# A fourth weight staging slot, with the opening splits of weight chunks and rotary heads reordered across ScalarE, VectorE and GpSimd

A Trainium2 kernel in raw Bass, reviewed for correctness before it was run.

## The reference

~~~python
import numpy as np
import jax
import jax.numpy as jnp
def _softmax(x, axis=-1):
    return jax.nn.softmax(x, axis=axis)
def _gelu(x):
    return jax.nn.gelu(x, approximate=True)
def _silu(x):
    return jax.nn.silu(x)
def _sigmoid(x):
    return jax.nn.sigmoid(x)
def _layernorm(x, axis=-1, eps=1e-05):
    m = jnp.mean(x, axis=axis, keepdims=True)
    v = jnp.var(x, axis=axis, keepdims=True)
    return (x - m) / jnp.sqrt(v + eps)
def _scatter_add(tgt, idx, src, axis=0):
    return tgt.at[idx].add(src)
def _segment_sum(src, seg, n):
    return jax.ops.segment_sum(src, seg, n)
kernel_name = 'mk_seq_preln_d1_jaxref_r8_ccb9d7'
def setup_inputs(seed: int=0):
    np.random.seed(seed)
    _w = jnp.asarray
    def _L0_attn_setup():
        import jax, jax.numpy as jnp
        import numpy as np
        B, S, D = (2, 512, 256)
        H, HKV, DH = (16, 4, 128)
        CHUNK = 64
        GROUPS = H // HKV
        def _alibi_slopes(n_heads):
            i = jnp.arange(1, n_heads + 1, dtype=jnp.float32)
            return jnp.exp2(-8.0 * i / n_heads)
        def _rope(x):
            s, d = (x.shape[2], x.shape[3])
            inv_freq = 1.0 / 10000.0 ** (jnp.arange(0, d, 2, dtype=jnp.float32) / d)
            freqs = jnp.arange(s, dtype=jnp.float32)[:, None] * inv_freq[None, :]
            cos = jnp.concatenate([jnp.cos(freqs), jnp.cos(freqs)], axis=-1)
            sin = jnp.concatenate([jnp.sin(freqs), jnp.sin(freqs)], axis=-1)
            x1, x2 = (x[..., :d // 2], x[..., d // 2:])
            rot = jnp.concatenate([-x2, x1], axis=-1)
            return x * cos[None, None] + rot * sin[None, None]
        def _lightning_attn(q, k, v):
            b, h, s, dh = q.shape
            nc = s // CHUNK
            lam = _alibi_slopes(h)
            r = jnp.arange(CHUNK, dtype=jnp.float32)
            diff = r[:, None] - r[None, :]
            diag = jnp.where(diff >= 0, jnp.exp(-lam[:, None, None] * diff), 0.0)
            q_dec = jnp.exp(-lam[:, None] * (r + 1.0))
            k_dec = jnp.exp(-lam[:, None] * (CHUNK - 1.0 - r))
            blk = jnp.exp(-lam * CHUNK)
            qc = q.reshape(b, h, nc, CHUNK, dh).transpose(2, 0, 1, 3, 4)
            kc = k.reshape(b, h, nc, CHUNK, dh).transpose(2, 0, 1, 3, 4)
            vc = v.reshape(b, h, nc, CHUNK, dh).transpose(2, 0, 1, 3, 4)
            def step(kv, inp):
                qi, ki, vi = inp
                scores = jnp.einsum('bhid,bhjd->bhij', qi, ki) * diag[None]
                o_intra = jnp.einsum('bhij,bhje->bhie', scores, vi)
                o_inter = jnp.einsum('bhid,bhde->bhie', qi * q_dec[None, :, :, None], kv)
                kv = blk[None, :, None, None] * kv + jnp.einsum('bhjd,bhje->bhde', ki * k_dec[None, :, :, None], vi)
                return (kv, o_intra + o_inter)
            kv0 = jnp.zeros((b, h, dh, dh), q.dtype)
            _, o = jax.lax.scan(step, kv0, (qc, kc, vc))
            return o.transpose(1, 2, 0, 3, 4).reshape(b, h, s, dh)
        key = jax.random.key(seed)
        ks = jax.random.split(key, 5)
        sc = 0.02
        return {'x': jax.random.normal(ks[0], (B, S, D), jnp.float32), 'wq': jax.random.normal(ks[1], (H * DH, D), jnp.float32) * sc, 'wk': jax.random.normal(ks[2], (HKV * DH, D), jnp.float32) * sc, 'wv': jax.random.normal(ks[3], (HKV * DH, D), jnp.float32) * sc, 'wo': jax.random.normal(ks[4], (D, H * DH), jnp.float32) * sc}
    _L0_attn_in = _L0_attn_setup()
    def _L0_ffn_setup():
        import jax, jax.numpy as jnp
        import numpy as np
        B, S, D, H = (4, 256, 256, 1024)
        def fwht(x):
            orig_shape = x.shape
            n = orig_shape[-1]
            x = x.reshape(-1, n)
            h = 1
            while h < n:
                xb = x.reshape(-1, n // (2 * h), 2, h)
                a = xb[:, :, 0, :]
                b = xb[:, :, 1, :]
                x = jnp.stack([a + b, a - b], axis=2).reshape(-1, n)
                h *= 2
            scale = jnp.asarray(1.0 / np.sqrt(n), dtype=x.dtype)
            return (x * scale).reshape(orig_shape)
        key = jax.random.key(seed)
        kx, k1, k2, k3 = jax.random.split(key, 4)
        x = jax.random.normal(kx, (B, S, D), dtype=jnp.float32)
        W1 = jax.random.normal(k1, (H, D), dtype=jnp.float32) * (1.0 / np.sqrt(D))
        W2 = jax.random.normal(k2, (D, H), dtype=jnp.float32) * (1.0 / np.sqrt(H))
        W3 = jax.random.normal(k3, (H, D), dtype=jnp.float32) * (1.0 / np.sqrt(D))
        return {'x': x, 'W1': W1, 'W2': W2, 'W3': W3}
    _L0_ffn_in = _L0_ffn_setup()
    _d = {'L0_attn_x': _L0_attn_in['x'], 'L0_attn_wq': _L0_attn_in['wq'], 'L0_attn_wk': _L0_attn_in['wk'], 'L0_attn_wv': _L0_attn_in['wv'], 'L0_attn_wo': _L0_attn_in['wo'], 'L0_ffn_W1': _L0_ffn_in['W1'], 'L0_ffn_W2': _L0_ffn_in['W2'], 'L0_ffn_W3': _L0_ffn_in['W3']}
    _x0 = _d['L0_attn_x']
    _d['L0_attn_x'] = jax.random.normal(jax.random.fold_in(jax.random.key(seed), 1), (4, 256, 256), dtype=_x0.dtype)
    del _x0
    return _d
def reference(L0_attn_x, L0_attn_wq, L0_attn_wk, L0_attn_wv, L0_attn_wo, L0_ffn_W1, L0_ffn_W2, L0_ffn_W3):
    def _L0_attn_ref(x, wq, wk, wv, wo):
        import jax, jax.numpy as jnp
        import numpy as np
        B, S, D = (2, 512, 256)
        H, HKV, DH = (16, 4, 128)
        CHUNK = 64
        GROUPS = H // HKV
        def _alibi_slopes(n_heads):
            i = jnp.arange(1, n_heads + 1, dtype=jnp.float32)
            return jnp.exp2(-8.0 * i / n_heads)
        def _rope(x):
            s, d = (x.shape[2], x.shape[3])
            inv_freq = 1.0 / 10000.0 ** (jnp.arange(0, d, 2, dtype=jnp.float32) / d)
            freqs = jnp.arange(s, dtype=jnp.float32)[:, None] * inv_freq[None, :]
            cos = jnp.concatenate([jnp.cos(freqs), jnp.cos(freqs)], axis=-1)
            sin = jnp.concatenate([jnp.sin(freqs), jnp.sin(freqs)], axis=-1)
            x1, x2 = (x[..., :d // 2], x[..., d // 2:])
            rot = jnp.concatenate([-x2, x1], axis=-1)
            return x * cos[None, None] + rot * sin[None, None]
        def _lightning_attn(q, k, v):
            b, h, s, dh = q.shape
            nc = s // CHUNK
            lam = _alibi_slopes(h)
            r = jnp.arange(CHUNK, dtype=jnp.float32)
            diff = r[:, None] - r[None, :]
            diag = jnp.where(diff >= 0, jnp.exp(-lam[:, None, None] * diff), 0.0)
            q_dec = jnp.exp(-lam[:, None] * (r + 1.0))
            k_dec = jnp.exp(-lam[:, None] * (CHUNK - 1.0 - r))
            blk = jnp.exp(-lam * CHUNK)
            qc = q.reshape(b, h, nc, CHUNK, dh).transpose(2, 0, 1, 3, 4)
            kc = k.reshape(b, h, nc, CHUNK, dh).transpose(2, 0, 1, 3, 4)
            vc = v.reshape(b, h, nc, CHUNK, dh).transpose(2, 0, 1, 3, 4)
            def step(kv, inp):
                qi, ki, vi = inp
                scores = jnp.einsum('bhid,bhjd->bhij', qi, ki) * diag[None]
                o_intra = jnp.einsum('bhij,bhje->bhie', scores, vi)
                o_inter = jnp.einsum('bhid,bhde->bhie', qi * q_dec[None, :, :, None], kv)
                kv = blk[None, :, None, None] * kv + jnp.einsum('bhjd,bhje->bhde', ki * k_dec[None, :, :, None], vi)
                return (kv, o_intra + o_inter)
            kv0 = jnp.zeros((b, h, dh, dh), q.dtype)
            _, o = jax.lax.scan(step, kv0, (qc, kc, vc))
            return o.transpose(1, 2, 0, 3, 4).reshape(b, h, s, dh)
        b, s, _ = x.shape
        q = jnp.einsum('bsd,ed->bse', x, wq).reshape(b, s, H, DH).transpose(0, 2, 1, 3)
        k = jnp.einsum('bsd,ed->bse', x, wk).reshape(b, s, HKV, DH).transpose(0, 2, 1, 3)
        v = jnp.einsum('bsd,ed->bse', x, wv).reshape(b, s, HKV, DH).transpose(0, 2, 1, 3)
        q = _rope(q)
        k = _rope(k)
        k = jnp.repeat(k, GROUPS, axis=1)
        v = jnp.repeat(v, GROUPS, axis=1)
        o = _lightning_attn(q, k, v)
        o = o.transpose(0, 2, 1, 3).reshape(b, s, H * DH)
        return jnp.einsum('bse,de->bsd', o, wo)
    def _L0_ffn_ref(x, W1, W2, W3):
        import jax, jax.numpy as jnp
        import numpy as np
        B, S, D, H = (4, 256, 256, 1024)
        def fwht(x):
            orig_shape = x.shape
            n = orig_shape[-1]
            x = x.reshape(-1, n)
            h = 1
            while h < n:
                xb = x.reshape(-1, n // (2 * h), 2, h)
                a = xb[:, :, 0, :]
                b = xb[:, :, 1, :]
                x = jnp.stack([a + b, a - b], axis=2).reshape(-1, n)
                h *= 2
            scale = jnp.asarray(1.0 / np.sqrt(n), dtype=x.dtype)
            return (x * scale).reshape(orig_shape)
        up_gate = jnp.einsum('bsd,hd->bsh', x, W1)
        up_lin = jnp.einsum('bsd,hd->bsh', x, W3)
        hidden = jax.nn.silu(up_gate) * up_lin
        hidden = fwht(hidden)
        out = jnp.einsum('bsh,dh->bsd', hidden, W2)
        return out
    x = L0_attn_x
    x = x + _L0_attn_ref(_layernorm(x, axis=-1), L0_attn_wq, L0_attn_wk, L0_attn_wv, L0_attn_wo)
    x = x + _L0_ffn_ref(_layernorm(x, axis=-1), L0_ffn_W1, L0_ffn_W2, L0_ffn_W3)
    return x
_drawn_inputs = setup_inputs
def setup_inputs(seed=0):
    import zlib
    import numpy as np
    out = dict(_drawn_inputs(seed))
    spreads = {}
    factors = {}
    for name, (base, spread) in spreads.items():
        noise = np.random.default_rng([zlib.crc32(name.encode()), seed]).standard_normal(out[name].shape)
        drawn = base * np.exp(spread * noise) if base else spread * noise
        out[name] = jnp.asarray(drawn.astype(out[name].dtype))
    for name, factor in factors.items():
        out[name] = (out[name] * factor).astype(out[name].dtype)
    return out
~~~

## The kernel before

This version passed the check below.

Parts that the change does not touch are left out, as marked.

~~~python
from contextlib import ExitStack
import numpy as np
import concourse.bass as bass
from concourse import mybir
F32 = mybir.dt.float32
F32R = mybir.dt.float32r
ALU = mybir.AluOpType
ACT = mybir.ActivationFunctionType
P = 128
D = 256
KD = D // P
SEQ = 256
NSEQ = 4
HALVES = 2
TOK = NSEQ * SEQ // HALVES
BH = TOK // SEQ
TT = TOK // P
HEADS = 16
KVH = 4
PAIRS = HEADS // 2
PPG = PAIRS // KVH
HID = 1024
HT = HID // P
EPS = 1e-5
UNITS = HALVES * PAIRS
CH = 1024
AT_K, AT_V, AT_Q, AT_O = 0, CH, 2 * CH, 6 * CH
W_COLS = 10 * CH
AT_W2 = AT_K
AT_FF = AT_Q
CHUNKS = [("wv", 0, AT_V), ("wq", 0, AT_Q), ("wk", 0, AT_K), ("wq", 1, AT_Q + CH), ("wo", 0, AT_O),
          ("wq", 2, AT_Q + 2 * CH), ("wo", 1, AT_O + CH), ("wq", 3, AT_Q + 3 * CH), ("wo", 2, AT_O + 2 * CH),
          ("wo", 3, AT_O + 3 * CH),
          ("w1", 0, AT_FF), ("w3", 0, AT_FF + CH), ("w1", 1, AT_FF + 2 * CH), ("w3", 1, AT_FF + 3 * CH),
          ("w2", 0, AT_W2), ("w2", 1, AT_W2 + CH)]
CHUNK_NO = {(w, i): n for n, (w, i, _) in enumerate(CHUNKS)}
SLOTS = 3
FIRST_CHUNKS = 5
FIRST = ((2, 0, D), (1, 0, D), (1, D, 2 * D))
FIRST_OF = {n: at for n, _, at in FIRST}
WARM_FIRST, WARM_NEXT = 13, 1
LOW_ON_DVE = (0, 3, 5, 7)
START = [("X", 0, k) for k in range(KD)] + [("K", 0, 0), ("Q", 0, 0), ("Q", 0, 1), ("V", 0, 0), ("V", 0, 1), ("V", 0, 2), ("V", 0, 3), ("Q", 0, 2), ("Q", 0, 3)]
def queries(u):
    c, p = divmod(u + 2, PAIRS)
    return [("Q", c, 2 * p), ("Q", c, 2 * p + 1)] if u + 2 < UNITS else []
def key(u):
    c, p = divmod(u + 2, PAIRS)
    return [("K", c, p // PPG)] if u + 2 < UNITS and p % PPG == 0 else []
def values(u):
    return [("V", 1, t) for t in range(TT)] if u == PAIRS else []
def turned(u):
    c, p = divmod(u, PAIRS)
    return [("X", c + 1, k) for k in range(KD)] if p == PAIRS - 3 else []
def unit_chunk(u):
    if u < PAIRS:
        return FIRST_CHUNKS + u if FIRST_CHUNKS + u < CHUNK_NO[("w1", 0)] else None
    return {9: CHUNK_NO[("w1", 0)], 11: CHUNK_NO[("w3", 0)],
            12: CHUNK_NO[("w1", 1)], 13: CHUNK_NO[("w3", 1)]}.get(u)
LIN = START + [i for u in range(UNITS) for i in values(u)[:2] + queries(u) + values(u)[2:] + key(u) + turned(u)]
LIN_NO = {item: n for n, item in enumerate(LIN)}
ROPE = [i for i in LIN if i[0] in "KQ"]
ROPE_NO = {item: n for n, item in enumerate(ROPE)}
V_NO = {item: n for n, item in enumerate(i for i in LIN if i[0] == "V")}
X_NO = {item: n for n, item in enumerate(i for i in LIN if i[0] == "X")}
SUM_ON_DVE = (0, 1, 2, 3)
ROPE_LOW_ON_DVE = (0, 1, 2, 3)
S_FIRST0, S_SECOND, S_FIRST1 = range(3)
S_OF_SEQ = (S_FIRST0, S_FIRST1)
W2_TILES = 4
FIRST_UNIT = 4
def build(nc, x, wk, wv, wq, wo, w1, w3, w2, cos, sin, decay, ident, hadamard, out):
    dram = {"wk": wk, "wv": wv, "wq": wq, "wo": wo, "w1": w1, "w3": w3, "w2": w2}
    with ExitStack() as ctx:
        def sb(name, shape, dt=F32):
            return ctx.enter_context(nc.sbuf_tensor(name, shape, dt))
        def sem(name):
            return ctx.enter_context(nc.semaphore(name))
        w_hi = sb("w_hi", [P, W_COLS], F32R)
        w_lo = sb("w_lo", [P, W_COLS], F32R)
        w_raw = sb("w_raw", [P, SLOTS, CH])
        x_sb = sb("x_sb", [P, HALVES * TT, D])
        xn = sb("xn", [P, TT, D])
        xt_hi = sb("xt_hi", [P, KD, TOK], F32R)
        xt_lo = sb("xt_lo", [P, KD, TOK], F32R)
        k_hi = sb("k_hi", [P, 2, TOK], F32R)
        k_lo = sb("k_lo", [P, 2, TOK], F32R)
        v_hid = sb("v_hid", [P, 2, TT * KVH * P], F32R)
        q_hid = sb("q_hid", [P, 2, 2 * 2 * TOK], F32R)
        rope_a = sb("rope_a", [P, 2, TOK])
        rope_b = sb("rope_b", [P, 2, TOK])
        qk = sb("qk", [P, 2, TOK])
        p_hi = sb("p_hi", [P, 3, TOK], F32R)
        p_lo = sb("p_lo", [P, 3, TOK], F32R)
        o_hi = sb("o_hi", [P, BH, 2, SEQ], F32R)
        o_lo = sb("o_lo", [P, BH, 2, SEQ], F32R)
        cos_sb = sb("cos_sb", [P, SEQ])
        sin_sb = sb("sin_sb", [P, SEQ])
        decay_sb = sb("decay_sb", [P, HEADS, SEQ])
        ident_sb = sb("ident_sb", [P, P])
        had_raw = sb("had_raw", [P, P])
# ... lines 102 to 108 left out
        bank = [ctx.enter_context(nc.psum_tensor(f"bank{i}", [P, 512], F32)) for i in range(8)]
# ... lines 110 to 123 left out
        ident_loaded, tables_loaded = sem("ident_loaded"), sem("tables_loaded")
        first_loaded = [sem(f"first_loaded{i}") for i in range(len(FIRST))]
        first_hi, first_lo = sem("first_hi"), sem("first_lo")
        decay_loaded = [sem(f"decay_loaded{i}") for i in range(4)]
        had_loaded = sem("had_loaded")
        w_loaded = [sem(f"w_loaded{s}") for s in range(SLOTS)]
        stored, zeroed = sem("stored"), sem("zeroed")
        w_hi_done, had_done = sem("w_hi_done"), sem("had_done")
        w_lo_dve, w_lo_pool = sem("w_lo_dve"), sem("w_lo_pool")
        stats_done, mv_done, eps_done = sem("stats_done"), sem("mv_done"), sem("eps_done")
# ... lines 134 to 152 left out
        def wait_low_weights(engine, n):
            on_dve = sum(m <= n for m in LOW_ON_DVE)
            if n in LOW_ON_DVE:
                engine.wait_ge(w_lo_dve, on_dve)
            else:
                engine.wait_ge(w_lo_pool, n + 1 - on_dve)
        def wait_rope_sum(engine, r):
            on_dve = sum(m <= r for m in SUM_ON_DVE)
            if r in SUM_ON_DVE:
                engine.wait_ge(rope_sum_dve, on_dve)
            else:
                engine.wait_ge(rope_sum_pool, r + 1 - on_dve)
        def wait_rope_low(engine, r):
            on_dve = sum(m <= r for m in ROPE_LOW_ON_DVE)
            if r in ROPE_LOW_ON_DVE:
                engine.wait_ge(rope_lo_dve, on_dve)
            else:
                engine.wait_ge(rope_lo_pool, r + 1 - on_dve)
        def lin_bank(n):
            return bank[n] if n < len(bank) else bank[n % 2]
        def rope_dst(item):
            kind, _, n = item
            if kind == "K":
                return k_hi[:, n % 2, :], k_lo[:, n % 2, :]
            return q_hi[:, n // 2 % 2, n % 2, :], q_lo[:, n // 2 % 2, n % 2, :]
        def w2_part(w, m):
            return w[:, AT_W2 + m * 512:AT_W2 + (m + 1) * 512]
        def w2_tile(w, h):
            return w[:, AT_W2:AT_W2 + 2 * CH].rearrange("p (c a d) -> p c a d", c=2, a=HT)[:, :, h, :]
        @block.sync
        def _(sp):
            def load_first(i):
                n, a, b = FIRST[i]
                w, j, _ = CHUNKS[n]
                sp.dma_start(w_raw[:, n % SLOTS, a:b], dram[w][j][:, a:b]).then_inc(first_loaded[i], 16)
            def load_chunk(n):
                if n >= SLOTS:
                    wait_low_weights(sp, n - SLOTS)
                w, i, _ = CHUNKS[n]
                a = FIRST_OF.get(n, 0)
                sp.dma_start(w_raw[:, n % SLOTS, a:], dram[w][i][:, a:]).then_inc(w_loaded[n % SLOTS], 16)
            def load_x(i):
                sp.dma_start(x_sb[:, 2 * i:2 * i + 2, :], x[i]).then_inc(x_loaded[i], 16)
            def load_decay(i):
                sp.dma_start(decay_sb[:, 4 * i:4 * i + 4, :], decay[i]).then_inc(decay_loaded[i], 16)
            load_x(0)
            load_first(0)
            load_first(1)
            load_first(2)
            load_chunk(0)
            load_chunk(1)
            sp.dma_start(cos_sb[:], cos).then_inc(tables_loaded, 16)
            sp.dma_start(sin_sb[:], sin).then_inc(tables_loaded, 16)
            load_chunk(2)
            sp.wait_ge(first_lo, len(FIRST))
            load_chunk(3)
            load_decay(0)
            load_chunk(4)
            load_decay(1)
            load_x(2)
            load_x(3)
            load_chunk(5)
            load_decay(2)
            load_decay(3)
            sp.dma_start(had_raw[:], hadamard).then_inc(had_loaded, 16)
            for n in range(6, len(CHUNKS)):
                load_chunk(n)
            for n in (0, 1, 2, 3, 4, 6):
                sp.wait_ge(out_done, n + 1)
                sp.dma_start(out[n], x_sb[:, n, :]).then_inc(stored, 16)
            sp.wait_ge(stored, 16 * HALVES * TT)
        @block.tensor
        def _(pe):
            def product(o, a_hi, a_lo, b_hi, b_lo, first, last, shared=False):
                pe.matmul(o, a_hi, b_hi, start=first, stop=False, skip_group_check=shared)
                pe.matmul(o, a_hi, b_lo, start=False, stop=False, skip_group_check=shared)
                return pe.matmul(o, a_lo, b_hi, start=False, stop=last, skip_group_check=shared)
            def lin_wait(item):
                n = LIN_NO[item]
                if n >= len(bank):
                    pe.wait_ge(lin_free, (n - 2 if n >= len(bank) + 2 else n - len(bank)) + 1)
                return lin_bank(n)
            def transpose_norm(dst, full, i, k):
                for t in range(TT):
                    if i == 3:
                        pe.wait_ge(xn_dve, 3 + t + 1)
                    else:
                        pe.wait_ge(xn_act, 1 + TT * (i - 1) + t + 1)
                    last = pe.transpose(dst[:, t * P:(t + 1) * P], xn[:, t, k * P:(k + 1) * P], ident_sb[:])
# ... lines 242 to 258 left out
            def project(item):
# ... lines 260 to 262 left out
                if h < 2 - (kind == "K"):
                    pe.wait_ge(first_lo, 1 if kind == "K" else 2 + h)
                else:
                    wait_low_weights(pe, CHUNK_NO[chunk])
# ... lines 267 to 273 left out
            def project_part(item, b):
                kind, c, h = item
                o = lin_wait(item)
                pe.wait_ge(first_lo, 1 if kind == "K" else 2 + h)
                at = (AT_K if kind == "K" else AT_Q) + h * KD * P
                i = slice(b * SEQ, (b + 1) * SEQ)
# ... lines 280 to 299 left out
            def scores(u, s):
# ... lines 301 to 307 left out
                if u:
                    pe.wait_ge(p_lo_done, 3 * (u - 1) + s + 1)
                if s == S_SECOND:
                    for b in range(BH):
                        a = slice(b * SEQ + P, (b + 1) * SEQ)
# ... lines 313 to 320 left out
            def attend(u, b):
                c, p = divmod(u, PAIRS)
                g = p // PPG
                pe.wait_ge(p_lo_done, 3 * u + (S_FIRST1 if b else S_SECOND) + 1)
                pe.wait_ge(lin_free, LIN_NO[("V", c, 2 * b + 1)] + 1)
                if 2 * u + b:
# ... lines 327 to 332 left out
                product(second, v_hi[:, 2 * b + 1, g, :], v_lo[:, 2 * b + 1, g, :],
                        p_hi[:, S_SECOND, a], p_lo[:, S_SECOND, a], False, True).then_inc(o_full, 1)
            def project_out(u, b):
                c, p = divmod(u, PAIRS)
# ... lines 337 to 349 left out
            def up(c, h):
                n = c * HT + h
                wait_low_weights(pe, CHUNK_NO[("w3", h // 4)])
                if n == 0:
                    pe.wait_ge(lin_free, len(LIN))
                if n == 1:
                    pe.wait_ge(p_lo_done, 3 * UNITS - 1)
# ... lines 357 to 416 left out
            project(("Q", 0, 2))
            scores(0, S_FIRST0)
            scores(0, S_SECOND)
            project(("Q", 0, 3))
            scores(0, S_FIRST1)
# ... lines 422 to 424 left out
            project(("K", 0, 1))
            scores(1, S_FIRST0)
            attend(0, 1)
            scores(1, S_SECOND)
            scores(1, S_FIRST1)
            project(("Q", 0, 6))
# ... lines 431 to 433 left out
            attend(1, 0)
            scores(2, S_FIRST0)
            scores(2, S_SECOND)
            scores(2, S_FIRST1)
            project(("Q", 0, 8))
# ... lines 439 to 443 left out
            project_out(1, 1)
            scores(3, S_FIRST0)
            attend(2, 1)
            scores(3, S_SECOND)
            scores(3, S_FIRST1)
            project(("Q", 0, 10))
# ... lines 450 to 452 left out
            for u in range(FIRST_UNIT, UNITS + 1):
                if u < UNITS:
                    scores(u, S_FIRST0)
                    scores(u, S_SECOND)
                if u == 0:
                    fill(START[10:])
# ... lines 459 to 495 left out
        def _(act):
            def high_first(i):
                n, a, b = FIRST[i]
                at = CHUNKS[n][2]
                act.wait_ge(first_loaded[i], 16)
                act.activation(w_hi[:, at + a:at + b], w_raw[:, n % SLOTS, a:b], ACT.Copy).then_inc(first_hi, 1)
            def high_weights(n):
                _, _, at = CHUNKS[n]
                a = FIRST_OF.get(n, 0)
                act.wait_ge(w_loaded[n % SLOTS], 16 * (n // SLOTS + 1))
                if n >= CHUNK_NO[("w1", 0)]:
                    i = (at - AT_Q) // CH
                    act.wait_ge(lin_full, LIN_NO[("Q", 1, 4 * i + 3)] + 1)
                act.activation(w_hi[:, at + a:at + CH], w_raw[:, n % SLOTS, a:], ACT.Copy).then_inc(w_hi_done, 1)
            def high_x(i, k):
                n = LIN_NO[("X", i, k)]
# ... lines 512 to 526 left out
            def high_v(c, t):
                n = LIN_NO[("V", c, t)]
                act.wait_ge(lin_full, n + 1)
                act.activation(v_hi[:, t, :, :].rearrange("p g e -> p (g e)"), lin_bank(n)[:],
                               ACT.Copy).then_inc(v_hi_done, 1)
            def swap(item):
                n, r = LIN_NO[item], ROPE_NO[item]
                act.wait_ge(lin_full, n + 1)
# ... lines 535 to 538 left out
                act.activation(rope_b[h:P, r % 2, :], lin_bank(n)[0:h], ACT.Copy).then_inc(swapped, 1)
            def high_rope(item):
                r = ROPE_NO[item]
                wait_rope_sum(act, r)
                act.activation(rope_dst(item)[0], qk[:, r % 2, :], ACT.Copy).then_inc(rope_hi, 1)
            def high_p(u, s):
                n = 3 * u + s
                act.wait_ge(mask_done, n + 1)
                if u:
                    act.wait_ge(o_full, 2 * u - (s == S_FIRST0))
                act.activation(p_hi[:, s, :], s_bank[s][:], ACT.Copy).then_inc(p_hi_done, 1)
            def high_o(u, b):
# ... lines 551 to 563 left out
            def high_w2(dc):
                _, _, at = CHUNKS[CHUNK_NO[("w2", dc)]]
                act.wait_ge(fly_done, 3 * (dc + 1))
                act.activation(w_hi[:, at:at + CH], xn_flat, ACT.Copy).then_inc(w2_hi_done, 1)
            def high_t(m):
                act.wait_ge(t_full, m + 1)
                dst = w2_part(w_hi, m) if m < W2_TILES else xt_hi[:, m - W2_TILES, :]
                act.activation(dst, t_bank[m % 2][:], ACT.Copy).then_inc(t_hi_done, 1)
            def fill(*lists):
                for items in lists:
                    for item in items:
                        if item[0] == "X":
                            high_x(*item[1:])
                        elif item[0] == "V":
                            high_v(*item[1:])
                        else:
                            swap(item)
            act.dma_start(ident_sb[:], ident).then_inc(ident_loaded, 16)
            act.dma_start(x_sb[:, 2:4, :], x[1]).then_inc(x_loaded[1], 16)
            high_first(0)
            high_first(1)
            high_first(2)
            norm_apply(0, (3,))
            high_x_first(0)
            high_x_first(1)
            high_weights(0)
            high_weights(1)
            swap(("K", 0, 0))
            swap(("Q", 0, 0))
            high_rope(("K", 0, 0))
            swap(("Q", 0, 1))
            high_v(0, 0)
            high_v(0, 1)
            high_rope(("Q", 0, 0))
            high_v(0, 2)
            high_rope(("Q", 0, 1))
            high_v(0, 3)
            high_weights(2)
            swap(("Q", 0, 2))
            high_weights(3)
            high_weights(4)
            swap(("Q", 0, 3))
            high_rope(("Q", 0, 2))
            high_p(0, S_FIRST0)
            high_p(0, S_SECOND)
            swap(("Q", 0, 4))
            high_rope(("Q", 0, 3))
            swap(("Q", 0, 5))
            high_o(0, 0)
            high_p(0, S_FIRST1)
            high_weights(5)
            high_weights(6)
            high_rope(("Q", 0, 4))
            swap(("K", 0, 1))
            high_o(0, 1)
            high_p(1, S_FIRST0)
            high_rope(("Q", 0, 5))
            swap(("Q", 0, 6))
            high_p(1, S_SECOND)
            high_weights(7)
            high_rope(("K", 0, 1))
            swap(("Q", 0, 7))
            high_p(1, S_FIRST1)
            high_o(1, 0)
            high_rope(("Q", 0, 6))
            high_p(2, S_FIRST0)
            high_p(2, S_SECOND)
            high_o(1, 1)
            swap(("Q", 0, 8))
            high_rope(("Q", 0, 7))
            swap(("Q", 0, 9))
            high_p(2, S_FIRST1)
            high_o(2, 0)
            high_weights(8)
            high_rope(("Q", 0, 8))
            swap(("K", 0, 2))
            high_o(2, 1)
            high_p(3, S_FIRST0)
            high_rope(("Q", 0, 9))
            high_p(3, S_SECOND)
            high_rope(("K", 0, 2))
            swap(("Q", 0, 10))
            swap(("Q", 0, 11))
            high_o(3, 0)
            high_p(3, S_FIRST1)
            for u in range(FIRST_UNIT, UNITS):
                if u:
                    before = queries(u - 1)
                    fill(key(u - 1) + turned(u - 1))
                    for item in before[:1]:
                        high_rope(item)
                    high_p(u, S_FIRST0)
                    for item in before[1:]:
                        high_rope(item)
                    high_o(u - 1, 1)
                    high_p(u, S_SECOND)
                fill(values(u)[:2] + queries(u)[:1])
                for item in key(u - 1) if u else []:
                    high_rope(item)
                fill(queries(u)[1:])
                high_p(u, S_FIRST1)
                if u in (UNITS - 2, UNITS - 1):
                    silu(u - UNITS + 2)
# ... lines 667 to 669 left out
                if unit_chunk(u) is not None:
                    high_weights(unit_chunk(u))
                if u % PAIRS == 4:
                    norm_apply(u // PAIRS + 1, range(TT))
# ... lines 674 to 685 left out
                silu(n)
                if n == 6:
                    high_t(2)
                    high_t(3)
                high_hid(n)
                if n == 4:
                    high_t(0)
                    high_t(1)
                if n == 7:
                    high_t(4)
                    high_t(5)
            for n in (5, 7):
                act.wait_ge(out_done, n + 1)
                act.dma_start(out[n], x_sb[:, n, :]).then_inc(stored, 16)
        @block.gpsimd
        def _(pool):
            def inverse_deviation(n, t):
                pool.wait_ge(eps_done, n + 1)
                pool.tensor_tensor(rstd[:, t], var_eps[:, t], minus_half[:, t], ALU.pow).then_inc(rstd_done, 1)
            def rope_add(item):
                r = ROPE_NO[item]
                pool.wait_ge(rope_parts, r + 1)
                if r >= 2:
                    wait_rope_low(pool, r - 2)
                pool.tensor_tensor(qk[:, r % 2, :], rope_a[:, r % 2, :], rope_b[:, r % 2, :],
                                   ALU.add).then_inc(rope_sum_pool, 1)
            def low_rope(item):
                r = ROPE_NO[item]
                hi, lo = rope_dst(item)
                pool.wait_ge(rope_hi, r + 1)
                pool.tensor_tensor(lo, qk[:, r % 2, :], hi.bitcast(F32), ALU.subtract).then_inc(rope_lo_pool, 1)
            def low_weights(n):
                _, _, at = CHUNKS[n]
                a = FIRST_OF.get(n, 0)
                pool.wait_ge(w_hi_done, n + 1)
                pool.tensor_tensor(w_lo[:, at + a:at + CH], w_raw[:, n % SLOTS, a:],
                                   w_hi[:, at + a:at + CH].bitcast(F32), ALU.subtract).then_inc(w_lo_pool, 1)
            def butterfly(dc, step):
                n = CHUNK_NO[("w2", dc)]
                if step:
                    pool.wait_ge(fly_done, 3 * dc + step)
                else:
                    pool.wait_ge(w_loaded[n % SLOTS], 16 * (n // SLOTS + 1))
                    if dc:
                        pool.wait_ge(w2_lo_done, dc)
                    else:
                        pool.wait_ge(lin_full, LIN_NO[("X", 2, KD - 1)] + 1)
                src, dst = w_raw[:, n % SLOTS, :], xn_flat
                if step == 1:
                    src, dst = dst, src
                s, d = (a.rearrange("p (m two r) -> p m two r", m=1 << step, two=2) for a in (src, dst))
                pool.tensor_tensor(d[:, :, 0, :], s[:, :, 0, :], s[:, :, 1, :], ALU.add)
                pool.tensor_tensor(d[:, :, 1, :], s[:, :, 0, :], s[:, :, 1, :], ALU.subtract).then_inc(fly_done, 1)
            pool.memset(minus_half[:], -0.5).then_inc(half_set, 1)
            pool.memset(o_hi[:, 0, :, :].bitcast(F32), 0.0).then_inc(zeroed, 1)
            pool.wait_ge(half_set, 1)
            inverse_deviation(0, slice(0, 2))
            inverse_deviation(1, slice(2, TT))
            low_weights(1)
            low_weights(2)
            rope_add(("Q", 0, 3))
            low_weights(4)
            low_rope(("Q", 0, 3))
            rope_add(("Q", 0, 4))
            rope_add(("Q", 0, 5))
            low_rope(("Q", 0, 4))
            rope_add(("K", 0, 1))
            low_rope(("Q", 0, 5))
            low_rope(("K", 0, 1))
            rope_add(("Q", 0, 6))
            low_weights(6)
            rope_add(("Q", 0, 7))
            low_rope(("Q", 0, 6))
            low_rope(("Q", 0, 7))
            rope_add(("Q", 0, 8))
            rope_add(("Q", 0, 9))
            low_rope(("Q", 0, 8))
            rope_add(("K", 0, 2))
            low_rope(("Q", 0, 9))
            low_rope(("K", 0, 2))
            inverse_deviation(2, slice(0, TT))
            rope_add(("Q", 0, 10))
            rope_add(("Q", 0, 11))
            low_weights(8)
            for u in range(FIRST_UNIT, UNITS):
                if u:
                    before = queries(u - 1)
                    for item in before[:1]:
                        low_rope(item)
                    if u % PAIRS == 3:
                        inverse_deviation(u // PAIRS + 2, slice(0, TT))
                    for item in key(u - 1):
                        rope_add(item)
                    for item in before[1:] + key(u - 1):
                        low_rope(item)
                for item in queries(u):
                    rope_add(item)
                if unit_chunk(u) is not None and unit_chunk(u) not in LOW_ON_DVE:
                    low_weights(unit_chunk(u))
                if u >= UNITS - 2:
                    for step in range(3):
# ... lines 787 to 789 left out
        def _(dve):
# ... lines 791 to 799 left out
            def tile_mean(i, t):
                dve.wait_ge(stats_done, TT * i + t + 1)
                dve.bn_aggr(mean_var[:, t, :], stats[:, t, :]).then_inc(mv_done, 1)
            def add_eps(i, t):
                dve.wait_ge(mv_done, TT * i + t.stop)
                dve.tensor_scalar(var_eps[:, t], mean_var[:, t, 1], EPS, None, ALU.add).then_inc(eps_done, 1)
            def norm_variance(i):
                for t in range(TT):
                    tile_mean(i, t)
                add_eps(i, slice(0, TT))
            def norm_shift(i, t):
                dve.wait_ge(rstd_done, i + 2)
                if i:
                    dve.wait_ge(xn_act, 1 + TT * (i - 1))
                dve.scalar_tensor_tensor(shift[:, t], mean_var[:, t, 0], -1.0, rstd[:, t], ALU.mult,
                                         ALU.mult).then_inc(shift_done, 1)
            def norm_apply(i, tiles):
                half = i % HALVES
                dve.wait_ge(rstd_done, i + 2 if i or tiles[0] >= 2 else 1)
                if i:
                    dve.wait_ge(lin_full, LIN_NO[("X", i - 1, KD - 1)] + 1)
                if i == 3:
                    dve.wait_ge(w2_lo_done, 2)
                for t in tiles:
                    dve.tensor_scalar(xn[:, t, :], x_sb[:, half * TT + t, :], mean_var[:, t, 0:1], rstd[:, t:t + 1],
                                      ALU.subtract, ALU.mult).then_inc(xn_dve, 1)
            def low_first(i):
                n, a, b = FIRST[i]
                at = CHUNKS[n][2]
                dve.wait_ge(first_hi, i + 1)
                dve.tensor_tensor(w_lo[:, at + a:at + b], w_raw[:, n % SLOTS, a:b],
                                  w_hi[:, at + a:at + b].bitcast(F32), ALU.subtract).then_inc(first_lo, 1)
            def low_weights(n):
                _, _, at = CHUNKS[n]
                dve.wait_ge(w_hi_done, n + 1)
                dve.tensor_tensor(w_lo[:, at:at + CH], w_raw[:, n % SLOTS, :], w_hi[:, at:at + CH].bitcast(F32),
                                  ALU.subtract).then_inc(w_lo_dve, 1)
            def low_x(i, k):
                n = LIN_NO[("X", i, k)]
                dve.wait_ge(x_hi_done, X_NO[("X", i, k)] + 1)
                dve.tensor_tensor(xt_lo[:, k, :], lin_bank(n)[:], xt_hi[:, k, :].bitcast(F32),
                                  ALU.subtract).then_inc(lin_free, 1)
            def low_x_first(b):
                n = LIN_NO[("X", 0, b)]
                i = slice(b * SEQ, (b + 1) * SEQ)
                dve.wait_ge(x_hi_done, b + 1)
                dve.tensor_tensor(xt_lo[:, :, i], lin_bank(n)[:].rearrange("p (k t) -> p k t", k=KD),
                                  xt_hi[:, :, i].bitcast(F32), ALU.subtract).then_inc(lin_free, 1)
            def low_v(c, t):
                n = LIN_NO[("V", c, t)]
                dve.wait_ge(v_hi_done, V_NO[("V", c, t)] + 1)
                dve.tensor_tensor(v_lo[:, t, :, :].rearrange("p g e -> p (g e)"), lin_bank(n)[:],
                                  v_hi[:, t, :, :].rearrange("p g e -> p (g e)").bitcast(F32),
                                  ALU.subtract).then_inc(lin_free, 1)
            def rotate(item):
                n, r = LIN_NO[item], ROPE_NO[item]
                dve.wait_ge(swapped, r + 1)
                if r >= 2:
                    wait_rope_sum(dve, r - 2)
                src, a, b = (m.rearrange("p (b t) -> p b t", b=BH)
                             for m in (lin_bank(n)[:], rope_a[:, r % 2, :], rope_b[:, r % 2, :]))
                c, s = (tb[:].unsqueeze(1).broadcast_to([P, BH, SEQ]) for tb in (cos_sb, sin_sb))
                dve.tensor_tensor(a, src, c, ALU.mult).then_inc(lin_free, 1)
                dve.tensor_tensor(b, b, s, ALU.mult).then_inc(rope_parts, 1)
            def rope_add(item):
                r = ROPE_NO[item]
                dve.wait_ge(rope_parts, r + 1)
                if r >= 2:
                    wait_rope_low(dve, r - 2)
                dve.tensor_tensor(qk[:, r % 2, :], rope_a[:, r % 2, :], rope_b[:, r % 2, :],
                                  ALU.add).then_inc(rope_sum_dve, 1)
            def low_rope(item):
                r = ROPE_NO[item]
                hi, lo = rope_dst(item)
                dve.wait_ge(rope_hi, r + 1)
                dve.tensor_tensor(lo, qk[:, r % 2, :], hi.bitcast(F32), ALU.subtract).then_inc(rope_lo_dve, 1)
            def mask(u, s):
# ... lines 877 to 882 left out
                src = s_bank[s][:].rearrange("p (h t) -> p h t", h=2)
                if s == S_SECOND:
                    table = table[:, :, 0:P].unsqueeze(1).broadcast_to([P, BH, 2, P])
                    src = s_bank[s][:].rearrange("p (b h t) -> p b h t", b=BH, h=2)
# ... lines 887 to 912 left out
            def low_w2(dc):
                _, _, at = CHUNKS[CHUNK_NO[("w2", dc)]]
                dve.wait_ge(w2_hi_done, dc + 1)
                dve.tensor_tensor(w_lo[:, at:at + CH], xn_flat, w_hi[:, at:at + CH].bitcast(F32),
# ... lines 917 to 928 left out
            def fill(*lists):
                for items in lists:
                    for item in items:
# ... lines 932 to 935 left out
                        else:
                            rotate(item)
            tile_stats(0, 0)
            tile_stats(0, 1)
            tile_mean(0, 0)
            tile_mean(0, 1)
            add_eps(0, slice(0, 2))
            tile_stats(0, 2)
            tile_stats(0, 3)
            tile_mean(0, 2)
            tile_mean(0, 3)
            add_eps(0, slice(2, TT))
            norm_apply(0, (0,))
            norm_apply(0, (1,))
            norm_shift(0, slice(3, TT))
            norm_apply(0, (2,))
            low_first(0)
            low_first(1)
            low_x_first(0)
            low_x_first(1)
            low_first(2)
            low_weights(0)
            dve.wait_ge(tables_loaded, 32)
            rotate(("K", 0, 0))
            rope_add(("K", 0, 0))
            rotate(("Q", 0, 0))
            low_rope(("K", 0, 0))
            rope_add(("Q", 0, 0))
            rotate(("Q", 0, 1))
            low_v(0, 0)
            rope_add(("Q", 0, 1))
            low_rope(("Q", 0, 0))
            low_v(0, 1)
            low_rope(("Q", 0, 1))
            low_v(0, 2)
            low_v(0, 3)
            mask(0, S_FIRST0)
            rotate(("Q", 0, 2))
            low_weights(3)
            rope_add(("Q", 0, 2))
            rotate(("Q", 0, 3))
            low_rope(("Q", 0, 2))
            mask(0, S_SECOND)
            mask(0, S_FIRST1)
            low_p(0, S_FIRST0)
            low_p(0, S_SECOND)
            tile_stats(1, 0)
            rotate(("Q", 0, 4))
            tile_mean(1, 0)
            low_o(0, 0)
            low_p(0, S_FIRST1)
            rotate(("Q", 0, 5))
            low_weights(5)
            mask(1, S_FIRST0)
            rotate(("K", 0, 1))
            low_o(0, 1)
            tile_stats(1, 1)
            mask(1, S_SECOND)
            mask(1, S_FIRST1)
            tile_stats(1, 2)
            low_p(1, S_FIRST0)
            tile_mean(1, 1)
            tile_mean(1, 2)
            low_p(1, S_SECOND)
            rotate(("Q", 0, 6))
            low_p(1, S_FIRST1)
            rotate(("Q", 0, 7))
            low_o(1, 0)
            mask(2, S_FIRST0)
            mask(2, S_SECOND)
            mask(2, S_FIRST1)
            low_p(2, S_FIRST0)
            low_p(2, S_SECOND)
            low_o(1, 1)
            rotate(("Q", 0, 8))
            tile_stats(1, 3)
            rotate(("Q", 0, 9))
            low_p(2, S_FIRST1)
            low_o(2, 0)
            mask(3, S_FIRST0)
            rotate(("K", 0, 2))
            low_weights(7)
            mask(3, S_SECOND)
            low_p(3, S_FIRST0)
            low_o(2, 1)
            low_p(3, S_SECOND)
            mask(3, S_FIRST1)
            tile_mean(1, 3)
            rotate(("Q", 0, 10))
            add_eps(1, slice(0, TT))
            rotate(("Q", 0, 11))
            low_p(3, S_FIRST1)
            low_o(3, 0)
            norm_shift(1, slice(0, TT))
            for u in range(FIRST_UNIT, UNITS):
                if u:
                    mask(u, S_FIRST0)
                    mask(u, S_SECOND)
                    fill(key(u - 1) + turned(u - 1))
                    low_p(u, S_FIRST0)
                    low_o(u - 1, 1)
                    low_p(u, S_SECOND)
                fill(values(u)[:1])
                mask(u, S_FIRST1)
# ... lines 1040 to 1049 left out
                fill(values(u)[3:])
                if unit_chunk(u) in LOW_ON_DVE:
                    low_weights(unit_chunk(u))
                i, p = u // PAIRS + 1, u % PAIRS
                for t in ((0,), (1, 2), (3,))[p] if p < 3 else ():
# ... lines 1055 to 1122 left out
def kernel(L0_attn_x, L0_attn_wq, L0_attn_wk, L0_attn_wv, L0_attn_wo, L0_ffn_W1, L0_ffn_W2, L0_ffn_W3):
# ... lines 1124 to 1130 left out
    for name, a in laid.items():
        a = np.ascontiguousarray(a)
        arrays[f"in_{name}"] = a
        args[name] = nc.dram_tensor(f"in_{name}", a.shape, mybir.dt.from_np(a.dtype), kind="ExternalInput").ap()
    out = nc.dram_tensor("out", (HALVES * TT, P, D), F32, kind="ExternalOutput").ap()
# ... lines 1136 to 1139 left out
~~~

## The change

The change gives the raw weight staging buffer a fourth slot, so chunk 3 can load at once instead of waiting for an earlier slot to drain. The second query chunk is then split into high and low parts ahead of the rest of the key chunk, because queries 4 and 5 are projected before key 1. The low part of the key chunk moves to VectorE, while the sum and low part of query 2 move to GpSimd. VectorE and ScalarE can then reach the first unit's mask and probability work sooner.

~~~diff
--- before.py
+++ after.py
@@ -33,14 +33,15 @@
           ("wo", 3, AT_O + 3 * CH),
           ("w1", 0, AT_FF), ("w3", 0, AT_FF + CH), ("w1", 1, AT_FF + 2 * CH), ("w3", 1, AT_FF + 3 * CH),
           ("w2", 0, AT_W2), ("w2", 1, AT_W2 + CH)]
 CHUNK_NO = {(w, i): n for n, (w, i, _) in enumerate(CHUNKS)}
-SLOTS = 3
+SLOTS = 4
 FIRST_CHUNKS = 5
 FIRST = ((2, 0, D), (1, 0, D), (1, D, 2 * D))
 FIRST_OF = {n: at for n, _, at in FIRST}
 WARM_FIRST, WARM_NEXT = 13, 1
-LOW_ON_DVE = (0, 3, 5, 7)
+HIGH_ORDER = (0, 1, 3, 2) + tuple(range(4, len(CHUNKS) - 2))
+LOW_ON_DVE = (0, 2, 5, 7)
 START = [("X", 0, k) for k in range(KD)] + [("K", 0, 0), ("Q", 0, 0), ("Q", 0, 1), ("V", 0, 0), ("V", 0, 1), ("V", 0, 2), ("V", 0, 3), ("Q", 0, 2), ("Q", 0, 3)]
 def queries(u):
     c, p = divmod(u + 2, PAIRS)
     return [("Q", c, 2 * p), ("Q", c, 2 * p + 1)] if u + 2 < UNITS else []
@@ -62,10 +63,10 @@
 ROPE = [i for i in LIN if i[0] in "KQ"]
 ROPE_NO = {item: n for n, item in enumerate(ROPE)}
 V_NO = {item: n for n, item in enumerate(i for i in LIN if i[0] == "V")}
 X_NO = {item: n for n, item in enumerate(i for i in LIN if i[0] == "X")}
-SUM_ON_DVE = (0, 1, 2, 3)
-ROPE_LOW_ON_DVE = (0, 1, 2, 3)
+SUM_ON_DVE = (0, 1, 2)
+ROPE_LOW_ON_DVE = (0, 1, 2)
 S_FIRST0, S_SECOND, S_FIRST1 = range(3)
 S_OF_SEQ = (S_FIRST0, S_FIRST1)
 W2_TILES = 4
 FIRST_UNIT = 4
@@ -203,9 +204,8 @@
             load_chunk(1)
             sp.dma_start(cos_sb[:], cos).then_inc(tables_loaded, 16)
             sp.dma_start(sin_sb[:], sin).then_inc(tables_loaded, 16)
             load_chunk(2)
-            sp.wait_ge(first_lo, len(FIRST))
             load_chunk(3)
             load_decay(0)
             load_chunk(4)
             load_decay(1)
@@ -597,17 +597,17 @@
             high_rope(("Q", 0, 0))
             high_v(0, 2)
             high_rope(("Q", 0, 1))
             high_v(0, 3)
+            high_weights(3)
+            swap(("Q", 0, 2))
+            high_p(0, S_FIRST0)
             high_weights(2)
-            swap(("Q", 0, 2))
-            high_weights(3)
+            swap(("Q", 0, 3))
+            high_p(0, S_SECOND)
+            high_rope(("Q", 0, 2))
+            swap(("Q", 0, 4))
             high_weights(4)
-            swap(("Q", 0, 3))
-            high_rope(("Q", 0, 2))
-            high_p(0, S_FIRST0)
-            high_p(0, S_SECOND)
-            swap(("Q", 0, 4))
             high_rope(("Q", 0, 3))
             swap(("Q", 0, 5))
             high_o(0, 0)
             high_p(0, S_FIRST1)
@@ -716,9 +716,9 @@
                 pool.tensor_tensor(lo, qk[:, r % 2, :], hi.bitcast(F32), ALU.subtract).then_inc(rope_lo_pool, 1)
             def low_weights(n):
                 _, _, at = CHUNKS[n]
                 a = FIRST_OF.get(n, 0)
-                pool.wait_ge(w_hi_done, n + 1)
+                pool.wait_ge(w_hi_done, HIGH_ORDER.index(n) + 1)
                 pool.tensor_tensor(w_lo[:, at + a:at + CH], w_raw[:, n % SLOTS, a:],
                                    w_hi[:, at + a:at + CH].bitcast(F32), ALU.subtract).then_inc(w_lo_pool, 1)
             def butterfly(dc, step):
                 n = CHUNK_NO[("w2", dc)]
@@ -741,12 +741,14 @@
             pool.wait_ge(half_set, 1)
             inverse_deviation(0, slice(0, 2))
             inverse_deviation(1, slice(2, TT))
             low_weights(1)
-            low_weights(2)
+            low_weights(3)
+            rope_add(("Q", 0, 2))
+            low_rope(("Q", 0, 2))
             rope_add(("Q", 0, 3))
+            low_rope(("Q", 0, 3))
             low_weights(4)
-            low_rope(("Q", 0, 3))
             rope_add(("Q", 0, 4))
             rope_add(("Q", 0, 5))
             low_rope(("Q", 0, 4))
             rope_add(("K", 0, 1))
@@ -830,9 +832,9 @@
                 dve.tensor_tensor(w_lo[:, at + a:at + b], w_raw[:, n % SLOTS, a:b],
                                   w_hi[:, at + a:at + b].bitcast(F32), ALU.subtract).then_inc(first_lo, 1)
             def low_weights(n):
                 _, _, at = CHUNKS[n]
-                dve.wait_ge(w_hi_done, n + 1)
+                dve.wait_ge(w_hi_done, HIGH_ORDER.index(n) + 1)
                 dve.tensor_tensor(w_lo[:, at:at + CH], w_raw[:, n % SLOTS, :], w_hi[:, at:at + CH].bitcast(F32),
                                   ALU.subtract).then_inc(w_lo_dve, 1)
             def low_x(i, k):
                 n = LIN_NO[("X", i, k)]
@@ -970,16 +972,14 @@
             low_v(0, 2)
             low_v(0, 3)
             mask(0, S_FIRST0)
             rotate(("Q", 0, 2))
-            low_weights(3)
-            rope_add(("Q", 0, 2))
-            rotate(("Q", 0, 3))
-            low_rope(("Q", 0, 2))
             mask(0, S_SECOND)
             mask(0, S_FIRST1)
             low_p(0, S_FIRST0)
+            rotate(("Q", 0, 3))
             low_p(0, S_SECOND)
+            low_weights(2)
             tile_stats(1, 0)
             rotate(("Q", 0, 4))
             tile_mean(1, 0)
             low_o(0, 0)
~~~

## The check

The check is the build for the chip, then a run in the instruction-level simulator with its race detector on. The run must end, and the outputs must be finite and agree with the reference within bounds. The ways it can end:

A. it passes
B. a data race: two accesses to the same memory (SBUF, PSUM or DRAM) that nothing orders, a PSUM bank conflict among them
C. a semaphore race: a wait that different increments can meet, or an increment or clear that is not ordered with a wait and can change what the wait sees
D. deadlock or hang: instructions wait on each other for ever, whether the build finds the cycle, the simulator stops, or the run times out
E. NaN or inf turns up in an output or on the way
F. wrong values: finite, but they differ from the reference by more than the check allows
G. a read of memory that was never written or still holds another tile's data, or an access out of bounds
H. the build refuses the kernel: no space, an operand or instruction that the hardware rules do not allow, or a check of the builder such as low-precision accumulation
I. the chip stops the program with an error

## The review, before the run

**SBUF space.** `w_raw` grows from 12,288 to 16,384 bytes per partition. The buffers shown now sum to 211,968 bytes. The Trainium skill's SBUF page gives about 208 KiB usable, which is 212,992, so 1,024 bytes remain for the seven hidden declaration lines. The code uses `stats`, `mean_var`, `var_eps`, `rstd`, `shift` and `minus_half` without a visible declaration, plus presumably a float32r Hadamard copy of 512 bytes. The small ones come to about 200 to 450 bytes with padding. It fits narrowly if nothing larger is hidden.

**Low-weight counts.** `wait_low_weights` needs ascending order on each engine.
- VectorE runs 0, 2, 5, 7 and GpSimd runs 1, 3, 4, 6, 8, 9 to 13.
- Chunk 2 waits `w_lo_dve` ≥ 2, chunk 3 `w_lo_pool` ≥ 2, chunk 4 ≥ 3 and chunk 6 ≥ 4. All match.

**High-weight counts.** ScalarE now issues 0, 1, 3, 2, 4 and onward. Both `low_weights` bodies wait on `HIGH_ORDER.index(n) + 1`, so chunk 3 needs 3 and chunk 2 needs 4. Safe.

**Slot reuse after the removed `first_lo` wait.**
- Chunk 3 goes to the fresh slot 3.
- Chunk 4 takes slot 0 after `w_lo_dve` ≥ 1. VectorE issues all three `low_first` calls before `low_weights(0)`, so that count also covers their reads.
- Chunk 5 overwrites slot 1, including the FIRST columns. SP has already passed that wait, and `w_lo_pool` ≥ 1 covers the rest.
- Chunk 6 takes slot 2 after `w_lo_dve` ≥ 2.
- `rotate` and `rope_add` already rely on a later VectorE increment covering an earlier instruction.
- The loads of each slot match `16 * (n // SLOTS + 1)`. The butterflies wait for 64 in slots 2 and 3.

**Chunk 2 on VectorE.** The VectorE `low_weights` has no `FIRST_OF` offset, so it rewrites `w_lo[:, AT_K:AT_K+256]`, which `low_first(0)` had already filled.
- The inputs are unchanged, so the values are identical.
- `("K", 0, 0)` read those columns earlier. VectorE has since waited for its `swapped` increment, which follows `lin_full`.
- The next PE reader of them is `("K", 1, 0)`, which for its weights waits only on `first_lo`. PE has passed `w_lo_dve` ≥ 2 for `("K", 0, 1)` by then. No race.

**Rotary counts.** Query 2 is number 3, so `r + 1 - on_dve` gives 1 on GpSimd, and query 3 gives 2.
- GpSimd adds and subtracts in ascending order.
- `rope_add` for numbers 3 and 4 waits for the VectorE low counts 2 and 3, which free the `qk` slots.
- `rotate` for number 5 waits `rope_sum_pool` ≥ 1, so `rope_a` and `rope_b` are free.

**Deadlock trace.**
- `mask(0, S_FIRST1)` now precedes `rotate(("Q", 0, 3))`. PE's `project(("Q", 0, 3))` is number 10 and needs `lin_free` ≥ 9, which `low_v(0, 3)` gives.
- `high_rope(("Q", 0, 2))` needs GpSimd's sum, hence `low_weights(3)` and `w_hi_done` ≥ 3. ScalarE has issued that already.
- `swap(("Q", 0, 4))` needs chunk 3's low part and `lin_free` ≥ 10, both available.
- `high_weights(6)` needs chunk 6, hence `low_weights(2)`, hence `w_hi_done` ≥ 4. ScalarE passed that point earlier.
- `project(("K", 0, 1))` needs `w_lo_dve` ≥ 2 and `lin_free` ≥ 12, from `rotate(("Q", 0, 4))`. That rotate needs GpSimd's first sum. No cycle.

**PSUM and order.** `lin_free` still rises in `LIN` order. Mask, `high_p` and `low_p` keep their order within unit 0. PE's visible bank waits are unchanged.

**Numerics.** The arithmetic is unchanged; only the engine and the order differ.

The least trusted place is the SBUF total, followed by the full-width VectorE subtraction for chunk 2.

Chances: A 82%, B 4%, C 1%, D 4%, E 0.5%, F 1%, G 1%, H 6%, I 0.5%.

Forecast: A

## The result

The version passed the check. It also gave the right result on a Trainium2 chip.

## An earlier try

An earlier version of this change was refused by the build:

~~~text
AssertionError: ran out of SBUF while allocating tensor decay_sb (dt.float32[128, 16, 256]); need 16384B, have 14176B (base=215168, top=229344)
  line 1136, in kernel: build(nc, out=out, **args)
  line 100, in build: decay_sb = sb("decay_sb", [P, HEADS, SEQ])
  line 77, in sb: return ctx.enter_context(nc.sbuf_tensor(name, shape, dt))
~~~

From that version to this one:

~~~diff
--- before.py
+++ after.py
@@ -28,19 +28,19 @@
 W_COLS = 10 * CH
 AT_W2 = AT_K
 AT_FF = AT_Q
 CHUNKS = [("wv", 0, AT_V), ("wq", 0, AT_Q), ("wk", 0, AT_K), ("wq", 1, AT_Q + CH), ("wo", 0, AT_O),
           ("wq", 2, AT_Q + 2 * CH), ("wo", 1, AT_O + CH), ("wq", 3, AT_Q + 3 * CH), ("wo", 2, AT_O + 2 * CH),
           ("wo", 3, AT_O + 3 * CH),
           ("w1", 0, AT_FF), ("w3", 0, AT_FF + CH), ("w1", 1, AT_FF + 2 * CH), ("w3", 1, AT_FF + 3 * CH),
           ("w2", 0, AT_W2), ("w2", 1, AT_W2 + CH)]
 CHUNK_NO = {(w, i): n for n, (w, i, _) in enumerate(CHUNKS)}
-SLOTS = 5
+SLOTS = 4
 FIRST_CHUNKS = 5
 FIRST = ((2, 0, D), (1, 0, D), (1, D, 2 * D))
 FIRST_OF = {n: at for n, _, at in FIRST}
 WARM_FIRST, WARM_NEXT = 13, 1
 HIGH_ORDER = (0, 1, 3, 2) + tuple(range(4, len(CHUNKS) - 2))
 LOW_ON_DVE = (0, 2, 5, 7)
 START = [("X", 0, k) for k in range(KD)] + [("K", 0, 0), ("Q", 0, 0), ("Q", 0, 1), ("V", 0, 0), ("V", 0, 1), ("V", 0, 2), ("V", 0, 3), ("Q", 0, 2), ("Q", 0, 3)]
 def queries(u):
     c, p = divmod(u + 2, PAIRS)
~~~

## Which parts matter

Each of these was run through the same check:

- the change without its part at lines 207 to 609 (from `sp.wait_ge(first_lo, len(FIRST))`) of the kernel before: failed with a data race ("RaceCondition: Single-core race (core 0) / READ(w_raw) without proper synchronization with prior op WRITE(w_raw) that updates w_loaded3 to 16, but this READ only waited on w_loaded3 >= 0. The prior op is SDMA packets on HWDGE queue of SP (qSPDynamicHW) engines 0,1,2,3,4,5,6,7,8,9,10,11,12,13,14,15 (#9 on engine 0). / Prior Instruction I-62 :  SP DMACopy wait:S[first_lo]>=3 out=[dt.float32@w_raw_set+3072:[[4096, 128], [1, 1024]]] in=[dt.float32@in_wq_set+131072:[[1024, 128], [1, 1024]]] queue=qSPDynamicHW mode=Copy oob_is_err=True cce_op=AluOpType.bypass ")
- the change without its part at lines 720 to 720 (from `pool.wait_ge(w_hi_done, n + 1)`) of the kernel before: passed the check
- the change without its part at lines 745 to 834 (from `low_weights(2)`) of the kernel before: read memory that it had not written, or went out of bounds ("RuntimeError: Attempt to read data for sbuf tensor w_lo (id: 7) accessed memory that's uninitialized")

## Why

The pass holds because three things agree: ScalarE's issue order, the counts waited for, and the engine that owns each low part.

**High counts.** ScalarE now issues `high_weights(3)` before `high_weights(2)`, so the third `w_hi_done` increment belongs to chunk 3 and the fourth to chunk 2. `HIGH_ORDER = (0, 1, 3, 2) + ...` records this. `HIGH_ORDER.index(n) + 1` gives 3 for chunk 3 and 4 for chunk 2; from chunk 4 on it equals `n + 1`.

The run that kept ScalarE's old order and SP's `first_lo` wait failed with a race on `w_raw`. The racing write is the load at `w_raw_set+3072` from `in_wq_set+131072`, which is chunk 3 in slot 3. With the old order the third increment comes from chunk 2. GpSimd's `low_weights(3)` then gets through with nothing ordering it after the load of slot 3. The printed message does not name the reader; GpSimd is deduced from the counts.

Restoring `pool.wait_ge(w_hi_done, n + 1)` alone passed. GpSimd's chunk 3 then waits for 4, one more than needed, and that extra wait closes no cycle. The new line on GpSimd may start work sooner, but correctness does not need it.

**Ownership.** `LOW_ON_DVE = (0, 2, 5, 7)` gives chunk 2 to VectorE and chunk 3 to GpSimd. Without the part at lines 745 to 834, GpSimd keeps `low_weights(2)`. Chunk 2 is then split on both engines and chunk 3 on neither. GpSimd's second increment still meets the PE's `w_lo_pool` ≥ 2 for chunk 3, and the run read uninitialized `w_lo`. The message gives no columns; chunk 3's are the ones left unwritten when the PE's wait for that chunk is met. That part also holds query 2's GpSimd calls and VectorE's wait, so the run does not test those separately.

**Space.** The earlier try with `SLOTS = 5` reached `decay_sb` at base 215168, with top 229344. One slot is 4,096 bytes, so four slots put the base at 211072. After `decay_sb`, `ident_sb` and `had_raw`, 864 bytes remain for the declarations left out. The build accepted them.

**Slot reuse without the `first_lo` wait.** Chunk 3 lands in slot 3, which nothing used before. Chunk 5 overwrites slot 1, whose first 512 columns `low_first(1)` and `low_first(2)` read. Before that SP has passed `w_lo_dve` ≥ 1 in `load_chunk(4)`, and VectorE issues all `low_first` calls before `low_weights(0)`. The remaining columns are covered by `w_lo_pool` ≥ 1. The race detector accepted the whole version; dropping only this wait, or keeping only it, was not run.

**Full-width chunk 2 on VectorE.** It rewrites `w_lo[:, AT_K:AT_K + 256]` with the values `low_first(0)` put there. `("K", 0, 0)` has read those columns by then, since VectorE has passed `dve.wait_ge(swapped, r + 1)` for that item. `("K", 0, 1)` waits for `w_lo_dve` ≥ 2.

**Rotary counts.** Query 2 is number 3, so waits on its sum and on its low part ask for a GpSimd count of 1. GpSimd issues numbers 3, 4, 5 in order. Leaving number 3 in either DVE tuple was not run.

**Not settled.** VectorE's `HIGH_ORDER` wait was never undone alone. `low_weights(2)` follows `low_p(0, S_SECOND)`, and ScalarE issues `high_weights(2)` before `high_p(0, S_SECOND)`, so the old count of 3 might also pass; not run. Whether the change is faster is not shown.

## On a chip

The version also gave the right result on a Trainium2 chip, so agreement there is shown, but the result printed reports neither timings nor how many runs were made. The load waits shown do not rely on load speed: each asks for the full count, 16 for each load and 32 for the two tables, and the Trainium skill's DMA page says only the full count means that all data has landed.

## The review in hindsight

The forecast of A was right. The deciding step was pairing ScalarE's new order with both `low_weights` bodies: "chunk 3 needs 3 and chunk 2 needs 4". The run that kept the old ScalarE order shows what breaks when that pairing is lost. The review's low-count table, with chunk 2 on VectorE and chunk 3 on GpSimd, is the other half; leaving out the GpSimd list, together with VectorE's new wait, gave the uninitialized read of `w_lo`.

The SBUF step was sound and properly ranked as least trusted. Its figure of 1,024 bytes left was a little high: the addresses in the earlier refusal give 864, because the base at `decay_sb` is 16,512 above the sum of the shown buffers rather than 16,384, and the top, 229344, is 32 below 224 KiB.

One distinction was not drawn. For GpSimd, a chunk 3 wait of 4 in place of 3 is merely stricter, and that run passed. The unsafe direction is a count that is met before chunk 3's own increment. This did not affect the forecast.

## What to carry to other kernels

When work that increments a shared counting semaphore is reordered, recompute which operation produces each count: a wait met by another operation's increment can become a race, as the run with the old ScalarE order showed, while a wait one count too high may still pass, as the restored GpSimd wait showed, but has to be traced for a cycle that would deadlock. When work moves between engines, check that each piece has exactly one producer on the engine that its waiter counts; a duplicate can satisfy a count and leave another piece unwritten. When a staging buffer gains a slot, add up SBUF per partition against the usable size, since one slot more than this version was refused.
